# Rebalancing ScalarE, VectorE, GpSimd and TensorE work around the phase boundaries of the attention and MoE sandwich kernel

A Trainium2 kernel in raw Bass, reviewed for correctness before it was run.

## The reference

~~~python
import numpy as np
import jax
import jax.numpy as jnp
def _softmax(x, axis=-1):
    return jax.nn.softmax(x, axis=axis)
def _gelu(x):
    return jax.nn.gelu(x, approximate=True)
def _silu(x):
    return jax.nn.silu(x)
def _sigmoid(x):
    return jax.nn.sigmoid(x)
def _layernorm(x, axis=-1, eps=1e-05):
    m = jnp.mean(x, axis=axis, keepdims=True)
    v = jnp.var(x, axis=axis, keepdims=True)
    return (x - m) / jnp.sqrt(v + eps)
def _scatter_add(tgt, idx, src, axis=0):
    return tgt.at[idx].add(src)
def _segment_sum(src, seg, n):
    return jax.ops.segment_sum(src, seg, n)
kernel_name = 'mk_sandwich_d1_jaxref_r8_5f1181'
def setup_inputs(seed: int=0):
    np.random.seed(seed)
    _w = jnp.asarray
    def _L0_attn_setup():
        import jax, jax.numpy as jnp
        import numpy as np
        D_MODEL = 256
        N_HEADS = 16
        D_HEAD = D_MODEL // N_HEADS
        key = jax.random.key(seed)
        kx, kq, kk, kv, ko = jax.random.split(key, 5)
        s = 1.0 / np.sqrt(D_MODEL)
        return {'x': jax.random.normal(kx, (4, 256, D_MODEL), dtype=jnp.float32), 'Wq': jax.random.normal(kq, (D_MODEL, D_MODEL), dtype=jnp.float32) * s, 'Wk': jax.random.normal(kk, (D_MODEL, D_MODEL), dtype=jnp.float32) * s, 'Wv': jax.random.normal(kv, (D_MODEL, D_MODEL), dtype=jnp.float32) * s, 'Wo': jax.random.normal(ko, (D_MODEL, D_MODEL), dtype=jnp.float32) * s}
    _L0_attn_in = _L0_attn_setup()
    def _L0_ffn_setup():
        import jax, jax.numpy as jnp
        import numpy as np
        H = 256
        NH = 16
        NOPE = 128
        ROPE = 64
        VD = 128
        QHD = NOPE + ROPE
        E = 16
        I = 176
        TOPK = 4
        NSH = 2
        SHI = I * NSH
        EPS = 1e-06
        B, S = (2, 128)
        def rmsnorm(x, w):
            return x * jax.lax.rsqrt(jnp.mean(x * x, axis=-1, keepdims=True) + EPS) * w
        key = jax.random.key(seed)
        ks = jax.random.split(key, 12)
        sd = lambda fan_in: 1.0 / np.sqrt(fan_in)
        return {'hidden_states': jax.random.normal(ks[0], (B, S, H), jnp.float32), 'positions': jnp.broadcast_to(jnp.arange(S, dtype=jnp.int32), (B, S)), 'ln1_w': jnp.ones((H,), jnp.float32), 'ln2_w': jnp.ones((H,), jnp.float32), 'q_w': jax.random.normal(ks[1], (NH * QHD, H), jnp.float32) * sd(H), 'kv_w': jax.random.normal(ks[2], (NH * (NOPE + VD) + ROPE, H), jnp.float32) * sd(H), 'o_w': jax.random.normal(ks[3], (H, NH * VD), jnp.float32) * sd(NH * VD), 'gate_w': jax.random.normal(ks[4], (E, H), jnp.float32) * sd(H), 'w1': jax.random.normal(ks[5], (E, 2 * I, H), jnp.float32) * sd(H), 'w2': jax.random.normal(ks[6], (E, H, I), jnp.float32) * sd(I), 'sh_gu_w': jax.random.normal(ks[7], (2 * SHI, H), jnp.float32) * sd(H), 'sh_down_w': jax.random.normal(ks[8], (H, SHI), jnp.float32) * sd(SHI)}
    _L0_ffn_in = _L0_ffn_setup()
    _d = {'L0_attn_x': _L0_attn_in['x'], 'L0_attn_Wq': _L0_attn_in['Wq'], 'L0_attn_Wk': _L0_attn_in['Wk'], 'L0_attn_Wv': _L0_attn_in['Wv'], 'L0_attn_Wo': _L0_attn_in['Wo'], 'L0_ffn_positions': _L0_ffn_in['positions'], 'L0_ffn_ln1_w': _L0_ffn_in['ln1_w'], 'L0_ffn_ln2_w': _L0_ffn_in['ln2_w'], 'L0_ffn_q_w': _L0_ffn_in['q_w'], 'L0_ffn_kv_w': _L0_ffn_in['kv_w'], 'L0_ffn_o_w': _L0_ffn_in['o_w'], 'L0_ffn_gate_w': _L0_ffn_in['gate_w'], 'L0_ffn_w1': _L0_ffn_in['w1'], 'L0_ffn_w2': _L0_ffn_in['w2'], 'L0_ffn_sh_gu_w': _L0_ffn_in['sh_gu_w'], 'L0_ffn_sh_down_w': _L0_ffn_in['sh_down_w']}
    _x0 = _d['L0_attn_x']
    _d['L0_attn_x'] = jax.random.normal(jax.random.fold_in(jax.random.key(seed), 1), (4, 512, 256), dtype=_x0.dtype)
    del _x0
    return _d
def reference(L0_attn_x, L0_attn_Wq, L0_attn_Wk, L0_attn_Wv, L0_attn_Wo, L0_ffn_positions, L0_ffn_ln1_w, L0_ffn_ln2_w, L0_ffn_q_w, L0_ffn_kv_w, L0_ffn_o_w, L0_ffn_gate_w, L0_ffn_w1, L0_ffn_w2, L0_ffn_sh_gu_w, L0_ffn_sh_down_w):
    def _L0_attn_ref(x, Wq, Wk, Wv, Wo):
        import jax, jax.numpy as jnp
        import numpy as np
        D_MODEL = 256
        N_HEADS = 16
        D_HEAD = D_MODEL // N_HEADS
        B, S, _ = x.shape
        scale = D_HEAD ** (-0.5)
        def split_heads(t):
            return t.reshape(B, S, N_HEADS, D_HEAD).transpose(0, 2, 1, 3)
        q = split_heads(x @ Wq.T)
        k = split_heads(x @ Wk.T)
        v = split_heads(x @ Wv.T)
        sim = jnp.einsum('bhsd,bhtd->bhst', q, k) * scale
        causal = jnp.tril(jnp.ones((S, S), dtype=bool))
        sim = jnp.where(causal[None, None], sim, -jnp.inf)
        weights = jax.nn.softmax(sim, axis=-1)
        out = jnp.einsum('bhst,bhtd->bhsd', weights, v)
        out = out.transpose(0, 2, 1, 3).reshape(B, S, D_MODEL)
        return out @ Wo.T
    def _L0_ffn_ref(hidden_states, positions, ln1_w, ln2_w, q_w, kv_w, o_w, gate_w, w1, w2, sh_gu_w, sh_down_w):
        import jax, jax.numpy as jnp
        import numpy as np
        H = 256
        NH = 16
        NOPE = 128
        ROPE = 64
        VD = 128
        QHD = NOPE + ROPE
        E = 16
        I = 176
        TOPK = 4
        NSH = 2
        SHI = I * NSH
        EPS = 1e-06
        B, S = (2, 128)
        def rmsnorm(x, w):
            return x * jax.lax.rsqrt(jnp.mean(x * x, axis=-1, keepdims=True) + EPS) * w
        b, s, h = hidden_states.shape
        x = rmsnorm(hidden_states, ln1_w)
        q = jnp.einsum('bsh,dh->bsd', x, q_w).reshape(b, s, NH, QHD)[..., :NOPE]
        kv = jnp.einsum('bsh,dh->bsd', x, kv_w)
        k = kv[..., :NH * NOPE].reshape(b, s, NH, NOPE)
        v = kv[..., NH * NOPE:NH * (NOPE + VD)].reshape(b, s, NH, VD)
        scale = QHD ** (-0.5)
        scores = jnp.einsum('bqnd,bknd->bnqk', q, k) * scale
        causal = jnp.tril(jnp.ones((s, s), bool))
        scores = jnp.where(causal, scores, -1000000000.0)
        p = jax.nn.softmax(scores, axis=-1)
        attn = jnp.einsum('bnqk,bknd->bqnd', p, v).reshape(b, s, NH * VD)
        attn_out = jnp.einsum('bsd,hd->bsh', attn, o_w)
        hid = hidden_states + attn_out
        x2 = rmsnorm(hid, ln2_w).reshape(-1, h)
        logits = x2 @ gate_w.T
        probs = jax.nn.softmax(logits, axis=-1)
        top_w, top_i = jax.lax.top_k(probs, TOPK)
        top_w = top_w / jnp.sum(top_w, axis=-1, keepdims=True)
        wfull = jnp.sum(jax.nn.one_hot(top_i, E, dtype=x2.dtype) * top_w[..., None], axis=1)
        gu = jnp.einsum('th,eih->tei', x2, w1)
        g, u = (gu[..., :I], gu[..., I:])
        act = jax.nn.silu(g) * u
        down = jnp.einsum('tei,ehi->teh', act, w2)
        routed = jnp.einsum('te,teh->th', wfull, down)
        sgu = x2 @ sh_gu_w.T
        sg, su = (sgu[..., :SHI], sgu[..., SHI:])
        shared = jax.nn.silu(sg) * su @ sh_down_w.T
        return hid + (routed + shared).reshape(b, s, h)
    x = L0_attn_x
    x = x + _layernorm(_L0_attn_ref(_layernorm(x, axis=-1), L0_attn_Wq, L0_attn_Wk, L0_attn_Wv, L0_attn_Wo), axis=-1)
    x = x + _layernorm(_L0_ffn_ref(_layernorm(x, axis=-1), L0_ffn_positions, L0_ffn_ln1_w, L0_ffn_ln2_w, L0_ffn_q_w, L0_ffn_kv_w, L0_ffn_o_w, L0_ffn_gate_w, L0_ffn_w1, L0_ffn_w2, L0_ffn_sh_gu_w, L0_ffn_sh_down_w), axis=-1)
    return x
_drawn_inputs = setup_inputs
def setup_inputs(seed=0):
    import zlib
    import numpy as np
    out = dict(_drawn_inputs(seed))
    spreads = {'L0_ffn_ln1_w': (1.0, 0.2), 'L0_ffn_ln2_w': (1.0, 0.2)}
    factors = {}
    for name, (base, spread) in spreads.items():
        noise = np.random.default_rng([zlib.crc32(name.encode()), seed]).standard_normal(out[name].shape)
        drawn = base * np.exp(spread * noise) if base else spread * noise
        out[name] = jnp.asarray(drawn.astype(out[name].dtype))
    for name, factor in factors.items():
        out[name] = (out[name] * factor).astype(out[name].dtype)
    return out
~~~

## The kernel before

This version passed the check below.

Parts that the change does not touch are left out, as marked.

~~~python
from contextlib import ExitStack
import concourse.bass as bass
from concourse import mybir
F32 = mybir.dt.float32
F32R = mybir.dt.float32r
BF16 = mybir.dt.bfloat16
ALU = mybir.AluOpType
ACT = mybir.ActivationFunctionType
AX = mybir.AxisListType
ds = bass.ds
P = 128
HI, LO = 0, 1
PARTS = ((HI, HI), (LO, HI), (HI, LO))
MASKED = -1e30
LN_EPS = 1e-5
RMS_EPS = 1e-6
def run_steps(eng, step, total, period, first, ahead):
    loops = (total - first - ahead) // period
    for k in range(first):
        step(0, k)
    with eng.Fori(0, loops) as it:
        for k in range(first, first + period):
# ... lines 23 to 25 left out
def sandwich_kernel(nc, x_d, qkv1_d, wo1_d, qkvo2_d, ln_w_d, gate_d, moe_d, stack_d, out_d):
    B, TB, D = x_d.shape
    C = D // P
    T = B * TB // P
    TPB = TB // P
    H1, H2 = 16, 2 * qkvo2_d.shape[0]
    DH1 = D // H1
    GH = P // DH1
    G1 = B * H1 // GH
    E = gate_d.shape[2]
    EI = 176
    MG, _, MGC, _ = moe_d.shape
    TOPK = 4
# ... lines 39 to 41 left out
    QOFF = [0]
    for kj in range(TPB):
        QOFF.append(QOFF[-1] + TB - P * kj)
    POFF = [P * qi * (qi + 1) // 2 for qi in range(TPB + 1)]
    CAUSAL = QOFF[TPB]
    ctx = ExitStack()
    with ctx:
        def sb(stack, name, shape, dt=F32):
            return stack.enter_context(nc.sbuf_tensor(name, shape, dt))
        def sem(name):
            return ctx.enter_context(nc.semaphore(name))
        bank = [ctx.enter_context(nc.psum_tensor(f"bank{i}", [P, 512], F32)) for i in range(8)]
# ... lines 54 to 150 left out
        PT1_BANK, STK_BANK, O1_BANK = (3, 4), (5, 6), 7
        def s1(t):
            return bank[S1_BANK[t]][:, S1_COL[t]:S1_COL[t] + P * (TPB - t)]
        def s2(t):
# ... lines 155 to 170 left out
        NE = MG * PER3
        SHC = 2 * EI // P
        SHU = SHC * B
# ... lines 174 to 185 left out
        def _(sp):
# ... lines 187 to 208 left out
            with sp.Fori(1, MG) as g:
                sp.wait_ge(e_split, g * MGC)
                sp.dma_start(raw_moe[:, :, :], moe_d[ds(g, 1)].rearrange("a p c n -> p (a c) n"))\
                    .then_inc(e_raw, 16)
# ... lines 213 to 221 left out
        def _(pool):
# ... lines 223 to 229 left out
            pool.wait_ge(const, 4)
            pool.tensor_copy(ident_b[:, :], ident[:, :]).then_inc(const, 1)
            pool.tensor_copy(mask_b[:, :], mask_f[:, :]).then_inc(const, 1)
            for i, cols in enumerate((slice(0, 2 * D), slice(2 * D, 3 * D))):
                pool.wait_ge(ph1_wh, i + 1)
                pool.tensor_tensor(qkv1_hl[:, LO, :, cols], qkv1[:, :, cols], f32(qkv1_hl[:, HI, :, cols]),
                                   ALU.subtract).then_inc(ph1_wl, 1)
            meet(pool, 0)
            pool.memset(v1_pad[:, :, :, :], 0.0).then_inc(a1_zero, 1)
# ... lines 239 to 244 left out
            def split2(raw, hi, lo, count, done):
                pool.tensor_copy(hi, raw).then_inc(b_half, 1)
                pool_wait(pool, b_half, count)
                pool.tensor_tensor(lo, raw, f32(hi), ALU.subtract).then_inc(done, 1)
            def split_qk(head, count):
                split2(*(w[:, 0:4 * C * P].rearrange("p (i h n) -> p i h n", i=2, h=2)[:, :, head, :]
# ... lines 251 to 263 left out
                if isinstance(n, int) and n >= N1:
                    return
                if not isinstance(n, int) or (n >= 2 and n + GH - 2 < N1):
                    pool_wait(pool, a1_pv, (n - 1) * TPB)
                    fill_v(it + (k + GH - 2) // GH, (k - 2) % GH)
            run_steps(pool, step1, N1, GH, 2, GH - 2)
            meet(pool, 1)
            pool.wait_ge(m_y, T // 2)
            pool.memset(acc[:, :, :], 0.0).then_inc(b_acc0, 1)
            for b in (1, 3):
                pool.wait_ge(m_u, TPB * (b + 1))
                tiles = slice(TPB * b, TPB * (b + 1))
                pool.tensor_tensor(x_sb[:, tiles, :], x_sb[:, tiles, :], mid_sb[:, tiles, :], ALU.add)\
                    .then_inc(m_x1, 1)
            pool.wait_ge(m_rms, 1)
            for i in range(T):
                pool.tensor_scalar(hs[:, i, :], x_sb[:, i, :], sm[:, 0, i:i + 1], sm[:, 1, i:i + 1],
                                   ALU.subtract, ALU.mult).then_inc(m_hs, 1)
            def step2(it, k):
                n = it * PER2 + k
# ... lines 284 to 303 left out
            pool.memset(f32(wT[:, :]), 0.0).then_inc(r_zero, 1)
            def split_moe(c, count):
                pool_wait(pool, e_half, count)
                pool.tensor_tensor(moe_hl[:, c, LO, :], raw_moe[:, c, :], f32(moe_hl[:, c, HI, :]),
                                   ALU.subtract).then_inc(e_split, 1)
            def take_rows(g, c):
                pool.tensor_copy(sel_c[:, c, :], sel_f[:, g, c, :]).then_inc(e_sel, 1)
            def all_rows(g0, g1):
                pool.memset(sel_f[:, g0:g1, :, :], 1.0).then_inc(r_sel, 1)
            def bound_rows(g0, g1, half, first_edge, count):
                pool.wait_ge(r_sel, count)
                part = sel_f[32 * half:32 * half + 32, g0:g1, :, :].rearrange("p g c n -> p (g c n)")
                skipped = g0 * MGC * P
                base, sign = (skipped, 1) if first_edge else (EI - 1 - skipped, -1)
                pool.affine_select(out=part, in_=part, compare_op=ALU.is_ge, fill=0.0, base=base,
                                   pattern=[[sign, (g1 - g0) * MGC * P]], channel_multiplier=-sign * EI)\
                    .then_inc(r_sel, 1)
            pool_wait(pool, e_raw, 16)
            for c in range(SHC):
                split_moe(c, c + 1)
            pool.wait_ge(r_tp, T // 2)
            pool.memset(acc[:, :, :], 0.0).then_inc(r_zero, 1)
            all_rows(0, 1)
            for i in range(4):
                bound_rows(0, 1, i // 2, i % 2 == 0, i + 1)
            pool.wait_ge(r_sel, 5)
            for c in range(SHC, MGC):
                take_rows(0, c)
                split_moe(c, c + 1)
            def step3(it, k):
                n = it * PER3 + k
                static = isinstance(n, int)
                if not static or n < NE:
                    pool_wait(pool, e_hh, n + 1)
                    pool.tensor_tensor(h_hl[:, k % 2, LO, :], h_t[:, k % 2, :], f32(h_hl[:, k % 2, HI, :]),
                                       ALU.subtract).then_inc(e_hlo, 1)
                if static and n == 0:
                    all_rows(1, MG)
                if static and 1 <= n <= 4:
                    pool.wait_ge(e_hlo, n + 1)
                    bound_rows(1, MG, (n - 1) // 2, n % 2 == 1, n + 5)
                    pool.wait_ge(r_sel, n + 6)
                m = k - 2
                if m >= 0 and place(m)[0] == B - 1 and (not static or it + m // PER3 + 1 < MG):
                    c = place(m)[1]
                    pool_wait(pool, e_raw, it * 16 + 16 * (m // PER3 + 2))
                    pool_wait(pool, e_dn, (n - 1) * C)
                    take_rows(it + (m // PER3 + 1), c)
                    split_moe(c, it * MGC + (MGC * (m // PER3 + 1) + c + 1))
            run_steps(pool, step3, NE + 2, PER3, PER3 + 2, 4)
            for b in range(B - 1):
                pool.wait_ge(f_u, TPB * (b + 1))
                tiles = slice(TPB * b, TPB * (b + 1))
                pool.tensor_tensor(u_out[:, tiles, :], u_out[:, tiles, :], x_sb[:, tiles, :], ALU.add)\
                    .then_inc(f_out, 1)
        @block.scalar
        def _(act):
            roots = [0]
            def take_root(cols=slice(0, T)):
                roots[0] += 1
                act.wait_ge(root_in, roots[0])
                act.activation(sm[:, 5, cols], sm[:, 3, cols], ACT.Sqrt).then_inc(root, 1)
            def take_xT1(b):
                for c in range(C):
                    act.wait_ge(ph1_tp, b * C + (c + 1))
                    if b >= 2:
                        act.wait_ge(ph1_mm, (b - 1) * 6)
                    act.activation(xT1[:, b % 2, HI, c, :], bank[c][:, :], ACT.Copy).then_inc(ph1_xT, 1)
            take_root(slice(0, TPB))
            act.wait_ge(w1_in, 16)
            for cols in (slice(0, 2 * D), slice(2 * D, 3 * D)):
                act.activation(qkv1_hl[:, HI, :, cols], qkv1[:, :, cols], ACT.Copy).then_inc(ph1_wh, 1)
            take_xT1(0)
            take_root(slice(TPB, T))
            for b in range(B):
                for m in range(4):
                    dst, scale = (q1_hl, SCALE1) if m < 2 else (k1_hl, 1.0)
                    act.wait_ge(ph1_mm, b * 6 + (m + 1))
                    act.activation(dst[:, b * 2 + m % 2, HI, :], bank[2 + m][:, :], ACT.Copy, scale=scale)\
                       .then_inc(ph1_hi, 1)
                if b == 0:
                    act.wait_ge(sel_in, 16)
                    act.activation(sel[:, :], sel_raw[:, :], ACT.Copy).then_inc(sel_ok, 1)
                if b + 1 < B:
                    take_xT1(b + 1)
                else:
                    act.wait_ge(gate_in, 16)
                    act.activation(gate_hl[:, :, HI, :], gate_raw[:, :, :], ACT.Copy).then_inc(gate_ok, 1)
                for i in range(2):
                    act.wait_ge(ph1_mm, b * 6 + (5 + i))
# ... lines 394 to 399 left out
            def take_stack(m_par, count):
                for w in range(2):
                    act.wait_ge(a1_sel, count + w + 1)
                    act.activation(stk[:, m_par, w, :], bank[STK_BANK[w]][:, :], ACT.Copy).then_inc(a1_stk, 1)
            def step1(it, k):
                n = it * GH + k
# ... lines 406 to 431 left out
                if softmax:
                    exp(2)
                    exp(3)
                if k % 2 == 0 and (not static or n // 2 + 1 < N1 // 2):
                    if not static or n >= 2:
                        act.wait_ge(a1_s, n * TPB)
                    take_stack((k // 2 + 1) % 2, n + 2)
            run_steps(act, step1, N1 + 1, GH, 2, 5)
            meet(act, 1)
            take_root()
            act.wait_ge(m_nrm, 1)
            for i in range(T):
                act.activation(mid_sb[:, i, :], bank[i // 2][:, D * (i % 2):D * (i % 2 + 1)], ACT.Identity,
                               bias=sm[:, 7, i:i + 1], scale=sm[:, 1, i:i + 1]).then_inc(m_u, 1)
            take_root()
            take_root()
            act.wait_ge(small_in, 16)
            act.wait_ge(m_rms, 1)
            def norm_half(b):
                for i in (TPB * b + 2, TPB * b + 3):
                    act.activation(mid_sb[:, i, :], x_sb[:, i, :], ACT.Identity, bias=sm[:, 7, i:i + 1],
                                   scale=sm[:, 9, i:i + 1]).then_inc(m_xna, 1)
            def take_xT(b):
                for c in range(C):
                    act.wait_ge(m_tp, b * C + c + 1)
                    act.activation(xT[:, HI, c, TB * b:TB * (b + 1)], bank[(b * C + c) % 4][:, :], ACT.Copy,
                                   scale=ln_w[:, 0, c:c + 1]).then_inc(m_hi, 1)
            for b in range(B):
# ... lines 460 to 463 left out
            def step2(it, k):
# ... lines 465 to 477 left out
                if prev:
                    for t in range(TPB):
# ... lines 480 to 483 left out
                        act.activation(pT2[:, HI, QOFF[kj]:QOFF[kj + 1]], bank[t][:, 0:TB - P * kj],
                                       ACT.Copy).then_inc(b_pth, 1)
                if here:
                    for t in range(TPB):
# ... lines 488 to 495 left out
                    for t in range(TPB):
                        qi = TPB - 1 - t
                        pt = p2[:, k % 2, POFF[qi]:POFF[qi + 1]]
                        act.activation(pt, pt, ACT.Copy, scale=stat2[:, 2, k % 2, t:t + 1]).then_inc(b_norm, 1)
                if prev:
                    act.wait_ge(b_pv, n * TPB)
                    if not static or n >= 2:
                        act.wait_ge(b_e, (n - 1) * C)
                    act.activation(o2[:, HI, :], bank[7][:, :], ACT.Copy).then_inc(b_oh, 1)
            run_steps(act, step2, N2 + 2, PER2, 4, 4)
            meet(act, 2)
            def moe_hi(c):
                act.activation(moe_hl[:, c, HI, :], raw_moe[:, c, :], ACT.Copy).then_inc(e_half, 1)
            act.wait_ge(e_raw, 16)
            for c in range(SHC):
                moe_hi(c)
            for i in range(T):
                act.wait_ge(r_hid, i // 2 + 1)
                act.activation(xn2[:, i, :], hs[:, i, :], ACT.Square, accum_out=sm[:, 10, i:i + 1]).then_inc(r_sq, 1)
            take_root()
            act.wait_ge(r_rms, 1)
            act.wait_ge(r_sq, T)
            def norm_half(b):
                for i in (TPB * b + 2, TPB * b + 3):
                    act.activation(xn2[:, i, :], hs[:, i, :], ACT.Copy, scale=sm[:, 1, i:i + 1]).then_inc(r_xna, 1)
            def take_xT(b):
                for c in range(C):
                    act.wait_ge(r_tp2, b * C + c + 1)
                    act.activation(xT[:, HI, c, TB * b:TB * (b + 1)], bank[b * C + c][:, :], ACT.Copy,
                                   scale=ln_w[:, 1, c:c + 1]).then_inc(r_hi, 1)
            for b in range(B):
                norm_half(b)
                if b:
                    take_xT(b - 1)
            take_xT(B - 1)
            for c in range(SHC, MGC):
                moe_hi(c)
            def take_weights(b):
                act.wait_ge(r_tp3, b + 1)
                act.activation(wT[0:E + 2, TB * b:TB * (b + 1)], bank[4 if b == 0 else 5][0:E + 2, :], ACT.Copy)\
                   .then_inc(r_wh, 1)
            def step3(it, k):
                n = it * PER3 + k
                static = isinstance(n, int)
                m = k - 2
                if m >= 0 and place(m)[0] == B - 1 and (not static or it + m // PER3 + 1 < MG):
                    act.wait_ge(e_raw, it * 16 + 16 * (m // PER3 + 2))
                    act.wait_ge(e_dn, (n - 1) * C)
                    moe_hi(place(m)[1])
                if static and n >= NE:
                    return
                act.wait_ge(e_g, n + 1)
                act.activation(h_s[:, k % 2, :], bank[k % 2][:, :], ACT.Silu).then_inc(e_silu, 1)
                act.wait_ge(e_h, n + 1)
                if not static or n >= 2:
                    act.wait_ge(e_dn, (n - 1) * C)
                act.activation(h_hl[:, k % 2, HI, :], h_t[:, k % 2, :], ACT.Copy).then_inc(e_hh, 1)
                if static and n == 0:
                    for b in range(B):
                        act.wait_ge(r_row, b + 1)
                        act.activation(lgT[:, TB * b:TB * (b + 1)], bank[4 + b % 2][0:2 * E, :], ACT.Copy)\
                           .then_inc(r_lgT, 1)
                if static and n == 1:
                    act.wait_ge(r_lg, 1)
                    act.activation(pr[:, :, :], bank[5][:, :].rearrange("p (t a e) -> p t a e", t=T, a=2)[:, :, 1, :],
                                   ACT.Copy).then_inc(r_lgl, 1)
                    act.wait_ge(r_sub, 1)
                    act.activation(pr[:, :, :], lg[:, :, :], ACT.Exp).then_inc(r_exp, 1)
                if static and n == SHU - 1:
                    act.wait_ge(r_zero, 1)
                    take_weights(0)
                    take_weights(1)
                if static and SHU <= n < SHU + B - 2:
                    take_weights(n - SHU + 2)
            run_steps(act, step3, NE, PER3, PER3 + 2, 3)
            take_root(slice(0, TPB * (B - 1)))
            take_root(slice(TPB * (B - 1), T))
            act.wait_ge(f_nrm, 1)
            for i in range(TPB * (B - 1)):
                act.activation(u_out[:, i, :], hs[:, i, :], ACT.Identity, bias=sm[:, 7, i:i + 1],
                               scale=sm[:, 1, i:i + 1]).then_inc(f_u, 1)
        @block.vector
        def _(dve):
            links = [0]
            def link(*instructions):
                for ins in instructions:
                    ins.then_inc(chain, 1)
                links[0] += len(instructions)
                dve.wait_ge(chain, links[0])
            roots = [0]
            mean, rstd, dif, var, tmp, rt, sq = (sm[:, i, :] for i in (0, 1, 2, 3, 4, 5, 6))
            def rsqrt(dst, cols):
                roots[0] += 1
# ... lines 589 to 593 left out
                link(dve.tensor_tensor(dst[:, cols], dst[:, cols], tmp[:, cols], ALU.mult))
            def row_stats(eps, square_mean=False, cols=slice(0, T)):
                mean_, dif_, var_, sq_, st = (a[:, cols] for a in (mean, dif, var, sq, st6))
                link(dve.tensor_tensor(mean_, st[:, :, 1], st[:, :, 4], ALU.add),
# ... lines 598 to 614 left out
            def norm(b):
                if b >= 2:
                    dve.wait_ge(ph1_tp, (b - 1) * C)
                for j in range(TPB):
                    i = b * TPB + j
                    dve.tensor_scalar(xn1[:, b % 2, j, :], x_sb[:, i, :], mean[:, i:i + 1], rstd[:, i:i + 1],
                                      ALU.subtract, ALU.mult).then_inc(ph1_xn, 1)
            load_stats(0)
            row_stats(LN_EPS, cols=slice(0, TPB))
            norm(0)
            for b in range(B):
                for c in range(C):
                    dve.wait_ge(ph1_xT, b * C + (c + 1))
                    dve.tensor_tensor(xT1[:, b % 2, LO, c, :], bank[c][:, :], f32(xT1[:, b % 2, HI, c, :]),
                                      ALU.subtract).then_inc(ph1_tlo, 1)
                if b == 0:
                    for later_b in range(1, B):
# ... lines 632 to 645 left out
            def step1(it, k):
# ... lines 647 to 649 left out
                def row_max(t):
                    qi = TPB - 1 - t
                    dve.wait_ge(a1_s, n * TPB + (t + 1 if t < 2 else TPB))
                    dve.tensor_reduce(stat1[:, 0, k % 2, t:t + 1], s1(t), AX.X, ALU.max,
                                      negate=True).then_inc(a1_max, 1)
                def take_pt(t):
                    kj = TPB - 1 - t
# ... lines 657 to 670 left out
                if softmax:
                    for i, (first, last) in enumerate(((0, 1), (1, TPB))):
# ... lines 673 to 676 left out
                        for t in range(first, last):
                            qi = TPB - 1 - t
                            pt = p1[:, k % 2, POFF[qi]:POFF[qi + 1]]
                            dve.tensor_scalar(pt, pt, stat1[:, 2, k % 2, t:t + 1], None, ALU.mult)\
                               .then_inc(a1_norm, 1)
# ... lines 682 to 684 left out
            run_steps(dve, step1, N1 + 1, GH, 2, 5)
            meet(dve, 1)
            for g in range(T // 2):
                dve.wait_ge(m_y, g + 1)
                link(*[dve.bn_stats(st6[:, 2 * g + r, :], bank[g][:, D * r:D * (r + 1)]) for r in range(2)])
            row_stats(LN_EPS)
            offset, rr, rms_scale = (sm[:, i, :] for i in (7, 8, 9))
            dve.scalar_tensor_tensor(offset, mean, -1.0, rstd, ALU.mult, ALU.mult).then_inc(m_nrm, 1)
            def add_u(b):
                dve.wait_ge(m_u, TPB * (b + 1))
                tiles = slice(TPB * b, TPB * (b + 1))
                link(dve.tensor_tensor(x_sb[:, tiles, :], x_sb[:, tiles, :], mid_sb[:, tiles, :], ALU.add))
            def x1_stats(b):
                link(*[dve.bn_stats(st6[:, i, :], x_sb[:, i, :]) for i in range(TPB * b, TPB * (b + 1))])
            add_u(0)
            x1_stats(0)
            add_u(2)
            dve.wait_ge(m_x1, 1)
            x1_stats(1)
            x1_stats(2)
            dve.wait_ge(m_x1, 2)
            x1_stats(3)
            row_stats(LN_EPS)
            link(dve.tensor_tensor(tmp, rstd, rstd, ALU.mult))
            link(dve.scalar_tensor_tensor(var, var, -LN_EPS, tmp, ALU.add, ALU.mult))
            dve.tensor_scalar(var, var, RMS_EPS, None, ALU.add).then_inc(root_in, 1)
            rsqrt(rr, slice(0, T))
            link(dve.tensor_tensor(rms_scale, rstd, rr, ALU.mult))
            dve.scalar_tensor_tensor(offset, mean, -1.0, rms_scale, ALU.mult, ALU.mult).then_inc(m_rms, 1)
            dve.wait_ge(small_in, 16)
            def norm_half(b):
                for i in (TPB * b, TPB * b + 1):
                    dve.tensor_scalar(mid_sb[:, i, :], x_sb[:, i, :], mean[:, i:i + 1], rms_scale[:, i:i + 1],
                                      ALU.subtract, ALU.mult).then_inc(m_xnd, 1)
            def take_xT(b):
                for c in range(C):
                    dve.wait_ge(m_hi, b * C + c + 1)
                    cols = slice(TB * b, TB * (b + 1))
                    dve.scalar_tensor_tensor(xT[:, LO, c, cols], bank[(b * C + c) % 4][:, :], ln_w[:, 0, c:c + 1],
                                             f32(xT[:, HI, c, cols]), ALU.mult, ALU.subtract).then_inc(m_lo, 1)
            for b in range(B):
                norm_half(b)
# ... lines 727 to 729 left out
            def step2(it, k):
# ... lines 731 to 733 left out
                if here:
                    for i in range(3):
                        dve.wait_ge(b_hi, n * 3 + (i + 1))
                        hi, lo = (v2_half(k, HI), v2_half(k, LO)) if i == 2 else (qk2[:, i, HI, :], qk2[:, i, LO, :])
                        dve.scalar_tensor_tensor(lo, bank[4 + i][:, :], SCALE2 if i == 0 else 1.0,
                                                 f32(hi), ALU.mult, ALU.subtract).then_inc(b_lo, 1)
                if prev:
                    for t in range(TPB):
                        kj = TPB - 1 - t
                        dve.wait_ge(b_pth, n * TPB + (t + 1 - TPB))
                        dve.tensor_tensor(pT2[:, LO, QOFF[kj]:QOFF[kj + 1]], bank[t][:, 0:TB - P * kj],
                                          f32(pT2[:, HI, QOFF[kj]:QOFF[kj + 1]]), ALU.subtract).then_inc(b_ptl, 1)
                if here:
                    for t in range(TPB):
                        dve.wait_ge(b_s, n * TPB + (t + 1))
                        dve.tensor_reduce(stat2[:, 0, k % 2, t:t + 1], s2(t), AX.X,
                                          ALU.max, negate=True).then_inc(b_max, 1)
                if not static or n >= 2:
                    b = (k - 2) // 2 % B
# ... lines 753 to 772 left out
            dve.wait_ge(r_sq, T)
            dve.tensor_scalar(var, sm[:, 10, :], 1.0 / D, RMS_EPS, ALU.mult, ALU.add).then_inc(root_in, 1)
            dve.wait_ge(root_in, roots[0] + 1)
            rsqrt(rstd, slice(0, T))
            dve.memset(wtok[:, :, 0:2], 1.0).then_inc(r_rms, 1)
            def norm_half2(b):
                for i in (TPB * b, TPB * b + 1):
                    dve.tensor_scalar(xn2[:, i, :], hs[:, i, :], rstd[:, i:i + 1], None, ALU.mult).then_inc(r_xn, 1)
            def take_xT2(b):
                for c in range(C):
                    dve.wait_ge(r_hi, b * C + c + 1)
                    cols = slice(TB * b, TB * (b + 1))
                    dve.scalar_tensor_tensor(xT[:, LO, c, cols], bank[b * C + c][:, :], ln_w[:, 1, c:c + 1],
                                             f32(xT[:, HI, c, cols]), ALU.mult, ALU.subtract).then_inc(r_lo, 1)
            for b in range(B):
                norm_half2(b)
# ... lines 789 to 794 left out
            def logits_less_max():
# ... lines 796 to 798 left out
                link(dve.tensor_reduce(col, lg[:, :, :], AX.X, ALU.max))
                dve.tensor_tensor(lg[:, :, :], lg[:, :, :], wide(col), ALU.subtract).then_inc(r_sub, 1)
            def probabilities():
                dve.wait_ge(r_exp, 1)
# ... lines 803 to 827 left out
            def take_weights(b):
                dve.wait_ge(r_wh, b + 1)
                cols = slice(TB * b, TB * (b + 1))
                dve.tensor_tensor(wT[32:32 + E + 2, cols], bank[4 if b == 0 else 5][0:E + 2, :], f32(wT[0:E + 2, cols]),
                                  ALU.subtract).then_inc(r_wl, 1)
            def final_tiles(g, bank_):
                dve.wait_ge(f_tp, g + 1)
# ... lines 835 to 901 left out
        def _(pe):
            def product(out, pairs, start=True, stop=True, **kw):
                for i, (a, b) in enumerate(pairs):
                    ins = pe.matmul(out, a, b, start=start and i == 0, stop=stop and i == len(pairs) - 1, **kw)
                return ins
            def mask_diagonal(scores, qi):
                pe.matmul(scores[:, P * qi:P * (qi + 1)], ident_b[:, :], mask_b[:, :], start=True, stop=False,
                          skip_group_check=True)
# ... lines 910 to 944 left out
            def stack(g, pair):
                for w, src in enumerate((q1_hl, k1_hl)):
                    product(bank[STK_BANK[w]][:, :],
                            [(sel[:, P * (4 * pair + 2 * w + a):P * (4 * pair + 2 * w + a + 1)], src[:, g, a, :])
                             for a in (HI, LO)]).then_inc(a1_sel, 1)
            def step1(it, k):
                n = it * GH + k
# ... lines 952 to 955 left out
                    stack(0, 0)
                def scores(t):
                    qi = TPB - 1 - t
                    rows = slice(64 * (k % 2), 64 * (k % 2) + 64)
                    if t == 0:
                        pe.wait_ge(a1_stk, n + (2 - k % 2))
                    if not static or n >= 1:
                        pe.wait_ge(a1_exp, n * TPB + (t + 1 if t < 2 else TPB) - TPB)
                    m = (k // 2) % 2
                    mask_diagonal(s1(t), qi)
                    pe.matmul(s1(t), stk[rows, m, 0, P * qi:P * (qi + 1)], stk[rows, m, 1, 0:P * (qi + 1)],
                              start=False, stop=True, skip_group_check=True).then_inc(a1_s, 1)
                def turn(t):
                    kj = TPB - 1 - t
                    pe.wait_ge(a1_norm, n * TPB + (t + 1 - TPB))
                    if not static or n >= 2 or t >= 2:
                        taken = a1_pta if t % 2 else a1_ptd
                        pe.wait_ge(taken, n * 2 + (t // 2 - 2))
                    for qi in range(kj, TPB):
                        ins = pe.transpose(bank[PT1_BANK[t % 2]][:, P * (qi - kj):P * (qi - kj + 1)],
                                           p1[:, (k - 1) % 2, POFF[qi] + P * kj:POFF[qi] + P * (kj + 1)],
                                           ident[:, :])
                    ins.then_inc(a1_t, 1)
                def values_of(t):
# ... lines 980 to 985 left out
                    pe.matmul(bank[O1_BANK][:, P * kj:TB], v1_pad[:, kj, prev, :], pT1[:, QOFF[kj]:QOFF[kj + 1]],
                              start=(prev == 0 and t == 0), stop=(prev == GH - 1 and t == TPB - 1),
                              skip_group_check=True).then_inc(a1_pv, 1)
                if values:
                    turn(0)
# ... lines 991 to 1031 left out
            def step2(it, k):
# ... lines 1033 to 1045 left out
                def scores(t):
# ... lines 1047 to 1050 left out
                    product(s2(t),
                            [(qk2[:, 0, s, P * qi:P * (qi + 1)], qk2[:, 1, m, 0:P * (qi + 1)]) for s, m in PARTS],
                            start=False, skip_group_check=True).then_inc(b_s, 1)
                def values_of(t):
                    kj = TPB - 1 - t
# ... lines 1056 to 1093 left out
                if not static or n >= 2:
# ... lines 1095 to 1097 left out
                    for c in range(C):
                        pe.wait_ge(b_lo, n * 3 + (c + 1) if here else N2 * 3)
                        if not static or n >= 3:
                            pe.wait_ge(b_acc, n * C + (c + 1 - 3 * C))
                        product(bank[4 + c][:, :], [(wo2_hl[:, s, D * head + P * c:D * head + P * (c + 1)], o2[:, m, :])
                                                    for s, m in PARTS]).then_inc(b_e, 1)
                if here:
# ... lines 1105 to 1108 left out
                        scores(t)
                if prev:
                    for t in range(TPB):
                        values_of(t)
            run_steps(pe, step2, N2 + 2, PER2, 4, 4)
            meet(pe, 2)
            for g in range(T // 2):
                turn_acc(g, bank[g], r_tp)
            pe.wait_ge(r_hid, T // 2)
            for b in range(B):
                pe.wait_ge(r_xn, 2 * (b + 1))
                pe.wait_ge(r_xna, 2 * (b + 1))
                for c in range(C):
                    for j in range(TPB):
                        ins = pe.transpose(bank[b * C + c][:, P * j:P * (j + 1)],
                                           xn2[:, TPB * b + j, P * c:P * (c + 1)], ident[:, :])
                    ins.then_inc(r_tp2, 1)
            def turn_weights(b):
                if b == 0:
                    pe.wait_ge(r_w, 1)
                if b >= 2:
                    pe.wait_ge(r_wl, b)
                for j in range(TPB):
                    ins = pe.transpose(bank[4 if b == 0 else 5][0:E + 2, P * j:P * (j + 1)], wtok[:, TPB * b + j, :],
                                       ident[:, :])
                ins.then_inc(r_tp3, 1)
            def step3(it, k):
                n = it * PER3 + k
                static = isinstance(n, int)
                b, c, opens, _, _ = place(k)
                cols = slice(TB * b, TB * (b + 1))
                def up(out, first):
                    return product(out, [(moe_hl[:, c, s, first + P * d:first + P * (d + 1)], xT[:, m, d, cols])
                                         for d in range(C) for s, m in PARTS])
                if not static or n < NE:
                    if b == 0:
                        pe.wait_ge(e_split, it * MGC + (MGC * (k // PER3) + c + 1))
                    if static and n == 0:
                        pe.wait_ge(r_lo, C)
                    if not static or n >= 2:
                        pe.wait_ge(e_silu, n - 1)
                    up(bank[k % 2][:, :], 0).then_inc(e_g, 1)
                    if k >= SHU:
                        if not static or n > SHU:
                            pe.wait_ge(e_sw, n - SHU)
                        if static and n < PER3 and opens:
                            pe.wait_ge(r_wl, b + 1)
                        pe.matmul(bank[4][:, :], sel_c[:, c, :], wT[:, cols], start=True, stop=True).then_inc(e_w, 1)
                    if static and n == 0:
                        pe.wait_ge(r_lo, 2 * C)
                    if not static or n >= 2:
                        pe.wait_ge(e_h, n - 1)
                    up(bank[2 + k % 2][:, :], C * P).then_inc(e_u, 1)
                if not static or n >= 1:
                    _, cc, opens, closes, runs = place(k - 1)
                    pe.wait_ge(e_hlo, n * 1)
                    for d in range(C):
                        if opens and (not static or n > 1):
                            pe.wait_ge(e_acc, it * (C * B) + C * runs)
                        product(bank[6 + d][:, :],
                                [(moe_hl[:, cc, s, 2 * C * P + P * d:2 * C * P + P * (d + 1)],
                                  h_hl[:, (k - 1) % 2, m, :]) for s, m in PARTS],
                                start=opens, stop=closes).then_inc(e_dn, 1)
                if static and n == 0:
                    pe.wait_ge(gate_lo, 1)
                    pe.wait_ge(r_lo, C * B)
                    for b in range(B):
                        if b >= 2:
                            pe.wait_ge(r_lgT, b - 1)
                        product(bank[4 + b % 2][0:2 * E, :],
                                [(gate_hl[:, d, :, :].rearrange("p a e -> p (a e)"), xT[:, m, d, TB * b:TB * (b + 1)])
                                 for d in range(C) for m in (HI, LO)]).then_inc(r_row, 1)
                if static and n == 1:
                    pe.wait_ge(r_lgT, B)
                    for i in range(T):
                        ins = pe.transpose(bank[5][:, 2 * E * i:2 * E * (i + 1)], lgT[:, P * i:P * (i + 1)],
                                           ident[0:2 * E, 0:2 * E])
                    ins.then_inc(r_lg, 1)
                if static and n == SHU - 1:
                    turn_weights(0)
                    turn_weights(1)
                if static and SHU <= n < SHU + B - 2:
                    turn_weights(n - SHU + 2)
                r = n - (NE - PER3) if static else 0
                if r > MGC and r < PER3 and r % MGC in (1, 2):
                    g = 2 * (r // MGC - 1) + r % MGC - 1
                    pe.wait_ge(e_acc, C * (B * MG + r // MGC))
                    if g:
                        pe.wait_ge(f_y, g)
# ... lines 1198 to 1202 left out
def kernel(**inputs):
# ... lines 1204 to 1207 left out
    D = x.shape[2]
    C = D // P
# ... lines 1210 to 1228 left out
    EI, SI = w1.shape[1] // 2, sh2.shape[1]
    MG, MGC = 5, 5
# ... lines 1231 to 1248 left out
    args = [nc.dram_tensor(n, a.shape, mybir.dt.from_np(a.dtype), kind="ExternalInput").ap()
            for n, a in arrays.items()]
    out = nc.dram_tensor("out_0", x.shape, F32, kind="ExternalOutput").ap()
# ... lines 1252 to 1254 left out
~~~

## The change

The change shortens the serial stretches between phases. VectorE normalises the last batch of the first block's output straight from PSUM while ScalarE does the other three. The square-root activation table is loaded ahead of use by a dummy activation. Splits of the later MoE chunks and the last transposes of the normalised tokens move into the early MoE steps, and the gate logits of batches 2 and 3 move from step n=0 to n=1. Two diagonal causal masks that share a PSUM bank become one matmul with a broadcast operand, and ScalarE's last square root moves behind its final normalisations.

~~~diff
--- before.py
+++ after.py
@@ -269,9 +269,9 @@
             run_steps(pool, step1, N1, GH, 2, GH - 2)
             meet(pool, 1)
             pool.wait_ge(m_y, T // 2)
             pool.memset(acc[:, :, :], 0.0).then_inc(b_acc0, 1)
-            for b in (1, 3):
+            for b in (1, 2):
                 pool.wait_ge(m_u, TPB * (b + 1))
                 tiles = slice(TPB * b, TPB * (b + 1))
                 pool.tensor_tensor(x_sb[:, tiles, :], x_sb[:, tiles, :], mid_sb[:, tiles, :], ALU.add)\
                     .then_inc(m_x1, 1)
@@ -328,9 +328,8 @@
                 bound_rows(0, 1, i // 2, i % 2 == 0, i + 1)
             pool.wait_ge(r_sel, 5)
             for c in range(SHC, MGC):
                 take_rows(0, c)
-                split_moe(c, c + 1)
             def step3(it, k):
                 n = it * PER3 + k
                 static = isinstance(n, int)
                 if not static or n < NE:
@@ -342,8 +341,10 @@
                 if static and 1 <= n <= 4:
                     pool.wait_ge(e_hlo, n + 1)
                     bound_rows(1, MG, (n - 1) // 2, n % 2 == 1, n + 5)
                     pool.wait_ge(r_sel, n + 6)
+                if static and 5 <= n < 5 + MGC - SHC:
+                    split_moe(n - 5 + SHC, n - 5 + SHC + 1)
                 m = k - 2
                 if m >= 0 and place(m)[0] == B - 1 and (not static or it + m // PER3 + 1 < MG):
                     c = place(m)[1]
                     pool_wait(pool, e_raw, it * 16 + 16 * (m // PER3 + 2))
@@ -362,8 +363,10 @@
             def take_root(cols=slice(0, T)):
                 roots[0] += 1
                 act.wait_ge(root_in, roots[0])
                 act.activation(sm[:, 5, cols], sm[:, 3, cols], ACT.Sqrt).then_inc(root, 1)
+            def load_root_table():
+                act.activation(sm[:, 5, 0:1], sm[:, 5, 0:1], ACT.Sqrt)
             def take_xT1(b):
                 for c in range(C):
                     act.wait_ge(ph1_tp, b * C + (c + 1))
                     if b >= 2:
@@ -437,11 +440,12 @@
                         act.wait_ge(a1_s, n * TPB)
                     take_stack((k // 2 + 1) % 2, n + 2)
             run_steps(act, step1, N1 + 1, GH, 2, 5)
             meet(act, 1)
+            load_root_table()
             take_root()
             act.wait_ge(m_nrm, 1)
-            for i in range(T):
+            for i in range(T - TPB):
                 act.activation(mid_sb[:, i, :], bank[i // 2][:, D * (i % 2):D * (i % 2 + 1)], ACT.Identity,
                                bias=sm[:, 7, i:i + 1], scale=sm[:, 1, i:i + 1]).then_inc(m_u, 1)
             take_root()
             take_root()
@@ -505,8 +509,9 @@
             run_steps(act, step2, N2 + 2, PER2, 4, 4)
             meet(act, 2)
             def moe_hi(c):
                 act.activation(moe_hl[:, c, HI, :], raw_moe[:, c, :], ACT.Copy).then_inc(e_half, 1)
+            load_root_table()
             act.wait_ge(e_raw, 16)
             for c in range(SHC):
                 moe_hi(c)
             for i in range(T):
@@ -527,10 +532,8 @@
                 norm_half(b)
                 if b:
                     take_xT(b - 1)
             take_xT(B - 1)
-            for c in range(SHC, MGC):
-                moe_hi(c)
             def take_weights(b):
                 act.wait_ge(r_tp3, b + 1)
                 act.activation(wT[0:E + 2, TB * b:TB * (b + 1)], bank[4 if b == 0 else 5][0:E + 2, :], ACT.Copy)\
                    .then_inc(r_wh, 1)
@@ -545,17 +548,19 @@
                 if static and n >= NE:
                     return
                 act.wait_ge(e_g, n + 1)
                 act.activation(h_s[:, k % 2, :], bank[k % 2][:, :], ACT.Silu).then_inc(e_silu, 1)
+                if static and n < B // 2:
+                    for b in (2 * n, 2 * n + 1):
+                        act.wait_ge(r_row, b + 1)
+                        act.activation(lgT[:, TB * b:TB * (b + 1)], bank[4 + b % 2][0:2 * E, :], ACT.Copy)\
+                           .then_inc(r_lgT, 1)
                 act.wait_ge(e_h, n + 1)
                 if not static or n >= 2:
                     act.wait_ge(e_dn, (n - 1) * C)
                 act.activation(h_hl[:, k % 2, HI, :], h_t[:, k % 2, :], ACT.Copy).then_inc(e_hh, 1)
-                if static and n == 0:
-                    for b in range(B):
-                        act.wait_ge(r_row, b + 1)
-                        act.activation(lgT[:, TB * b:TB * (b + 1)], bank[4 + b % 2][0:2 * E, :], ACT.Copy)\
-                           .then_inc(r_lgT, 1)
+                if static and 2 <= n < 2 + MGC - SHC:
+                    moe_hi(n - 2 + SHC)
                 if static and n == 1:
                     act.wait_ge(r_lg, 1)
                     act.activation(pr[:, :, :], bank[5][:, :].rearrange("p (t a e) -> p t a e", t=T, a=2)[:, :, 1, :],
                                    ACT.Copy).then_inc(r_lgl, 1)
@@ -568,13 +573,13 @@
                 if static and SHU <= n < SHU + B - 2:
                     take_weights(n - SHU + 2)
             run_steps(act, step3, NE, PER3, PER3 + 2, 3)
             take_root(slice(0, TPB * (B - 1)))
-            take_root(slice(TPB * (B - 1), T))
             act.wait_ge(f_nrm, 1)
             for i in range(TPB * (B - 1)):
                 act.activation(u_out[:, i, :], hs[:, i, :], ACT.Identity, bias=sm[:, 7, i:i + 1],
                                scale=sm[:, 1, i:i + 1]).then_inc(f_u, 1)
+            take_root(slice(TPB * (B - 1), T))
         @block.vector
         def _(dve):
             links = [0]
             def link(*instructions):
@@ -690,21 +695,22 @@
             row_stats(LN_EPS)
             offset, rr, rms_scale = (sm[:, i, :] for i in (7, 8, 9))
             dve.scalar_tensor_tensor(offset, mean, -1.0, rstd, ALU.mult, ALU.mult).then_inc(m_nrm, 1)
             def add_u(b):
-                dve.wait_ge(m_u, TPB * (b + 1))
                 tiles = slice(TPB * b, TPB * (b + 1))
                 link(dve.tensor_tensor(x_sb[:, tiles, :], x_sb[:, tiles, :], mid_sb[:, tiles, :], ALU.add))
             def x1_stats(b):
                 link(*[dve.bn_stats(st6[:, i, :], x_sb[:, i, :]) for i in range(TPB * b, TPB * (b + 1))])
+            link(*[dve.tensor_scalar(mid_sb[:, i, :], bank[i // 2][:, D * (i % 2):D * (i % 2 + 1)], mean[:, i:i + 1],
+                                     rstd[:, i:i + 1], ALU.subtract, ALU.mult) for i in range(T - TPB, T)])
+            add_u(3)
+            x1_stats(3)
+            dve.wait_ge(m_u, TPB)
             add_u(0)
             x1_stats(0)
-            add_u(2)
-            dve.wait_ge(m_x1, 1)
-            x1_stats(1)
-            x1_stats(2)
-            dve.wait_ge(m_x1, 2)
-            x1_stats(3)
+            for b in (1, 2):
+                dve.wait_ge(m_x1, b)
+                x1_stats(b)
             row_stats(LN_EPS)
             link(dve.tensor_tensor(tmp, rstd, rstd, ALU.mult))
             link(dve.scalar_tensor_tensor(var, var, -LN_EPS, tmp, ALU.add, ALU.mult))
             dve.tensor_scalar(var, var, RMS_EPS, None, ALU.add).then_inc(root_in, 1)
@@ -961,9 +967,14 @@
                         pe.wait_ge(a1_stk, n + (2 - k % 2))
                     if not static or n >= 1:
                         pe.wait_ge(a1_exp, n * TPB + (t + 1 if t < 2 else TPB) - TPB)
                     m = (k // 2) % 2
-                    mask_diagonal(s1(t), qi)
+                    if t < 2:
+                        mask_diagonal(s1(t), qi)
+                    elif t == 2:
+                        pe.matmul(bank[S1_BANK[2]][:, P:3 * P], ident_b[:, :],
+                                  mask_b[:, :].unsqueeze(1).to_broadcast([P, 2, P]), start=True, stop=False,
+                                  skip_group_check=True)
                     pe.matmul(s1(t), stk[rows, m, 0, P * qi:P * (qi + 1)], stk[rows, m, 1, 0:P * (qi + 1)],
                               start=False, stop=True, skip_group_check=True).then_inc(a1_s, 1)
                 def turn(t):
                     kj = TPB - 1 - t
@@ -1114,16 +1125,24 @@
             meet(pe, 2)
             for g in range(T // 2):
                 turn_acc(g, bank[g], r_tp)
             pe.wait_ge(r_hid, T // 2)
-            for b in range(B):
+            def turn_xn(b):
                 pe.wait_ge(r_xn, 2 * (b + 1))
                 pe.wait_ge(r_xna, 2 * (b + 1))
                 for c in range(C):
                     for j in range(TPB):
                         ins = pe.transpose(bank[b * C + c][:, P * j:P * (j + 1)],
                                            xn2[:, TPB * b + j, P * c:P * (c + 1)], ident[:, :])
                     ins.then_inc(r_tp2, 1)
+            for b in range(B - 1):
+                turn_xn(b)
+            def logits(b):
+                if b >= 2:
+                    pe.wait_ge(r_lgT, b - 1)
+                product(bank[4 + b % 2][0:2 * E, :],
+                        [(gate_hl[:, d, :, :].rearrange("p a e -> p (a e)"), xT[:, m, d, TB * b:TB * (b + 1)])
+                         for d in range(C) for m in (HI, LO)]).then_inc(r_row, 1)
             def turn_weights(b):
                 if b == 0:
                     pe.wait_ge(r_w, 1)
                 if b >= 2:
@@ -1154,12 +1173,16 @@
                         if static and n < PER3 and opens:
                             pe.wait_ge(r_wl, b + 1)
                         pe.matmul(bank[4][:, :], sel_c[:, c, :], wT[:, cols], start=True, stop=True).then_inc(e_w, 1)
                     if static and n == 0:
+                        turn_xn(B - 1)
                         pe.wait_ge(r_lo, 2 * C)
                     if not static or n >= 2:
                         pe.wait_ge(e_h, n - 1)
                     up(bank[2 + k % 2][:, :], C * P).then_inc(e_u, 1)
+                if static and n == 1:
+                    logits(2)
+                    logits(3)
                 if not static or n >= 1:
                     _, cc, opens, closes, runs = place(k - 1)
                     pe.wait_ge(e_hlo, n * 1)
                     for d in range(C):
@@ -1171,14 +1194,10 @@
                                 start=opens, stop=closes).then_inc(e_dn, 1)
                 if static and n == 0:
                     pe.wait_ge(gate_lo, 1)
                     pe.wait_ge(r_lo, C * B)
-                    for b in range(B):
-                        if b >= 2:
-                            pe.wait_ge(r_lgT, b - 1)
-                        product(bank[4 + b % 2][0:2 * E, :],
-                                [(gate_hl[:, d, :, :].rearrange("p a e -> p (a e)"), xT[:, m, d, TB * b:TB * (b + 1)])
-                                 for d in range(C) for m in (HI, LO)]).then_inc(r_row, 1)
+                    logits(0)
+                    logits(1)
                 if static and n == 1:
                     pe.wait_ge(r_lgT, B)
                     for i in range(T):
                         ins = pe.transpose(bank[5][:, 2 * E * i:2 * E * (i + 1)], lgT[:, P * i:P * (i + 1)],
~~~

## The check

The check is the build for the chip, then a run in the instruction-level simulator with its race detector on. The run must end, and the outputs must be finite and agree with the reference within bounds. The ways it can end:

A. it passes
B. a data race: two accesses to the same memory (SBUF, PSUM or DRAM) that nothing orders, a PSUM bank conflict among them
C. a semaphore race: a wait that different increments can meet, or an increment or clear that is not ordered with a wait and can change what the wait sees
D. deadlock or hang: instructions wait on each other for ever, whether the build finds the cycle, the simulator stops, or the run times out
E. NaN or inf turns up in an output or on the way
F. wrong values: finite, but they differ from the reference by more than the check allows
G. a read of memory that was never written or still holds another tile's data, or an access out of bounds
H. the build refuses the kernel: no space, an operand or instruction that the hardware rules do not allow, or a check of the builder such as low-precision accumulation
I. the chip stops the program with an error

## The review, before the run

Sizes: B=4, TPB=4, T=16, C=2, MGC=5. Since `SHC = 2 * EI // P`, SHC=2 and SHU=8.

**First block's tail.**
- ScalarE now raises `m_u` to 12. The visible waits are GpSimd at 8 and 12 and VectorE at `TPB`, so all are reachable.
- VectorE reads banks 6 and 7 (tiles 12..15) while ScalarE reads banks 0..5, so no bank is shared.
- `add_u(3)` follows a `link` of the four `tensor_scalar`s. GpSimd owns x_sb tiles 4..11 and VectorE owns 0..3 and 12..15, so they are disjoint.
- `mean`, `rstd` and `offset` are rewritten only after `m_x1` reaches 2. That implies `m_u` 12, so ScalarE's reads are over.

**Merged mask.**
- Tiles t=2 and t=3 share a bank, which the common `TPB` waits confirm. With columns 0 and 256, the diagonals are 128..256 and 256..384, exactly `P:3 * P`.
- The start matmul clears the bank's written bits. s1(2) then overwrites 0..128 and adds on 128..256, and s1(3) adds on 256..384. The Trainium skill's PSUM page gives this rule.
- The wait at t=2 is already `n * TPB` on `a1_exp`, so the early write to t=3's columns is safe.
- The moving operand is [P, 2, P] against a 256-column 2-D output. Element counts agree, and a builder that insists on equal ranks is a small risk.

**MoE chunk splits.**
- `moe_hi` runs c=2,3,4 at n=2,3,4, giving `e_half` 3..5. `split_moe` runs at n=5,6,7 with counts 3..5.
- TensorE needs `e_split` 3,4,5 at k=8,9,10, which come from earlier GpSimd steps.
- The reload of raw_moe waits for `e_split` 5, reached at n=7. ScalarE waits for `e_raw` 32 at n=8, so this can stall but makes no cycle.
- `take_rows` still precedes the matching split in GpSimd order, as TensorE's read of `sel_c` relies on.

**Transposes and logits.**
- `turn_xn(3)` comes after up(0), which needs only `e_split` 1 and `r_lo` 2. Neither depends on batch 3.
- Bank 0 is free at `r_lo` 2 and bank 2 at `r_lo` 4. Banks 4..7 are reused only after `r_lo` 8.
- ScalarE's and VectorE's batch-3 copies are queued ahead of the MoE steps. They wait only for `turn_xn(3)`, which TensorE issues before its `r_lo` 8 wait.
- logits(2) and logits(3) wait for `r_lgT` 1 and 2, raised by ScalarE at n=0. ScalarE raises 3 and 4 at n=1 after `r_row` 3 and 4, before waiting for `e_h` 2. TensorE's wait for `r_lgT` 4 comes after both products. No cycle.

**Final order.** ScalarE now waits for `f_nrm` before the second `take_root`. This needs VectorE to raise `f_nrm` before it waits for that second root. Those VectorE lines are not shown. The split into 12 and 4 columns fits that order, but if `f_nrm` came after both row statistics, the two engines would hang.

**Least trusted place.** The other candidate is `load_root_table`, which rewrites `sm[:, 5, 0:1]` with no semaphore.
- Its read is initialised, positive and ordered after the earlier root.
- VectorE's old reads of that column are over by the meet.
- In its first use, the next `take_root` writes the same column on the same engine. No wait on the dummy's completion stands between them.
- ScalarE is a strict FIFO and the value is overwritten before anyone reads it, so the result is right. Only a detector that distrusts same-engine write-after-write would object. The second use is followed by `r_sq`, which VectorE awaits before raising `root_in`.

The algebra is unchanged: `(y - mean) * rstd` replaces scale plus offset.

Chances: A 0.66, B 0.11, C 0.02, D 0.11, E 0.01, F 0.03, G 0.01, H 0.04, I 0.01.

Forecast: A

## The result

The version failed with a data race.

~~~text
RaceCondition: Single-core race (core 0)
WRITE(sm) without proper synchronization with prior op WRITE(sm) which is Activation instruction #495, but this WRITE is only synchronized with Activation instructions through #494.
Prior Instruction I-1244 : ACT Activation wait:S[fence1]>=5 out=[dt.float32@sm_set+80:[[192, 128], [1, 1]]] in=[dt.float32@sm_set+80:[[192, 128], [1, 1]], 0, 1, 0] func=ActivationFunctionType.Sqrt 
Current Instruction I-1246 : ACT Activation wait:S[root_in]>=3 out=[dt.float32@sm_set+80:[[192, 128], [1, 16]]] in=[dt.float32@sm_set+48:[[192, 128], [1, 16]], 0, 1, 0] func=ActivationFunctionType.Sqrt  update:S[root]++1
~~~

## The repair

A later version passed the same check. Against the failing version:

~~~diff
--- before.py
+++ after.py
@@ -359,19 +359,19 @@
                     .then_inc(f_out, 1)
         @block.scalar
         def _(act):
             roots = [0]
             def take_root(cols=slice(0, T)):
                 roots[0] += 1
                 act.wait_ge(root_in, roots[0])
                 act.activation(sm[:, 5, cols], sm[:, 3, cols], ACT.Sqrt).then_inc(root, 1)
             def load_root_table():
-                act.activation(sm[:, 5, 0:1], sm[:, 5, 0:1], ACT.Sqrt)
+                act.activation(sm[:, 11, 0:1], ident[:, 0:1], ACT.Sqrt)
             def take_xT1(b):
                 for c in range(C):
                     act.wait_ge(ph1_tp, b * C + (c + 1))
                     if b >= 2:
                         act.wait_ge(ph1_mm, (b - 1) * 6)
                     act.activation(xT1[:, b % 2, HI, c, :], bank[c][:, :], ACT.Copy).then_inc(ph1_xT, 1)
             take_root(slice(0, TPB))
             act.wait_ge(w1_in, 16)
             for cols in (slice(0, 2 * D), slice(2 * D, 3 * D)):
~~~

## Why

**The fault.** The change adds a dummy activation to bring in the square-root table early:

`act.activation(sm[:, 5, 0:1], sm[:, 5, 0:1], ACT.Sqrt)`

It has no `.then_inc(...)`, so no wait can be met by its own completion; only a wait on a later compute instruction of ScalarE, or an explicit drain of ScalarE, could show it. Its output is row 5 of `sm`, column 0. After `meet(act, 1)` the next call is `take_root()`, which writes the whole of row 5:

`act.activation(sm[:, 5, cols], sm[:, 3, cols], ACT.Sqrt).then_inc(root, 1)`

Its only wait is `act.wait_ge(root_in, roots[0])`.

**How the message arises.** The tool's addresses match these two lines. The prior write is at `sm_set+80` with one element, and 5 rows of 16 columns is 80. The current write is at `sm_set+80` with 16 elements and reads from `sm_set+48`, which is row 3.

The wait `root_in>=3` identifies the call. ScalarE's two earlier `take_root` calls, for `slice(0, TPB)` and `slice(TPB, T)`, use counts 1 and 2. The third is the one after `load_root_table()` in the hunk behind `meet(act, 1)`. The prior instruction carries a wait on `fence1`, which fits that meet, although the body of `meet` is not printed.

`root_in` is raised by VectorE after its own `meet(dve, 1)`. What VectorE can pass on about ScalarE is therefore the work ScalarE finished before the meet, which fits "only synchronized with Activation instructions through #494". The dummy is #495. It comes after the meet and signals nothing, so `root_in` reaching 3 says nothing about it. Both instructions write column 0, and the detector does not take issue order on ScalarE as an ordering of these two writes.

**The second call.** The dummy after `meet(act, 2)` looks ordered under the same rule. VectorE runs `dve.wait_ge(r_sq, T)` before raising `root_in`, and `r_sq` comes from ScalarE instructions later than the dummy. The run stopped at the first call, so this is not run.

**The repair.** One line changes: the dummy now writes `sm[:, 11, 0:1]` and reads `ident[:, 0:1]`. The partition step of 192 in the tool text is 12 rows of 16, so row 11 exists and is the last. `take_root` does not touch row 11. The two writes no longer share an address, so no ordering between them is needed.

Reading `ident` also removes the dependence on row 5's old contents. The function is still a Sqrt, so the line keeps its purpose. This removes the overlap itself and does not merely silence the report.

The diff against the failing version holds nothing else, and the result passed. The merged mask, the moved MoE splits and logits, the VectorE normalisation of the last batch and the moved final `take_root` therefore have no part in the fault.

**Not settled.** The evidence does not show whether a semaphore on the dummy with a ScalarE wait on it would also have passed (not run).

## On a chip

Probably only the checker objects: both writes are ScalarE instructions, the Trainium skill's PSUM page calls that engine's queue strict FIFO, and the later write also waits for VectorE's statistics through `root_in`. The Trainium skill's VectorE page does measure stale same-engine reads without a semaphore, but nothing shown measures two ScalarE writes to one address. If the dummy's write did land last and before VectorE read the row, column 0 would hold a wrong root and tile 0 would be normalised wrongly.

## The review in hindsight

The review named the cause but chose another letter. It pointed at `load_root_table`, saw that "No wait on the dummy's completion stands between them", and gave B 0.11. It then closed the point with "ScalarE is a strict FIFO and the value is overwritten before anyone reads it, so the result is right."

That step argues about the value, while the check also runs a race detector. The review left unchecked whether the detector accepts issue order on one engine, and bet that it does: "Only a detector that distrusts same-engine write-after-write would object."

The kernel itself shows the stricter rule. ScalarE's Square writes `xn2[:, i, :]` and raises `r_sq`. ScalarE then runs `act.wait_ge(r_sq, T)`, a wait on its own increments, before `norm_half` writes `xn2` again. VectorE's `link` waits on `chain` after its own instructions, and GpSimd waits on its own `r_sel` in `bound_rows`. Against that habit, an activation with no increment, followed by a write to the same column, was the odd one out.

The review's treatment of the second call fits the code. Its doubt about `f_nrm` and its small risk over the broadcast operand are answered by the repaired version, which keeps those lines and passed.

## What to carry to other kernels

When a change adds an instruction only for its side effect, such as loading an activation table, treat its output as a real write and find the next read or write of the same bytes. If it raises no semaphore, check whether that access waits, directly or through another engine, for the increment of a later compute instruction or for an explicit drain of the dummy's engine. The detector here did not accept program order on one engine between two writes, so give such a dummy a scratch location that no other instruction touches, and check repeats of the dummy against each other.
